# A change to a kernel

A Trainium2 kernel in Tile for eight cores. Each change is traced through the code before it is run; then its result is given, and at the end why.

## The inputs

From the reference program:

~~~python
kernel_name = 'mk_conv_seq_d4_conv_nhwc64_106bd7'
~~~

The reference program's inputs, by name, type and shape, before any split over the cores:

~~~text
x: bfloat16 [4, 64, 64, 64]
L0_conv_Wq: bfloat16 [64, 64]
L0_conv_bq: bfloat16 [64]
L0_conv_Wk: bfloat16 [64, 64]
L0_conv_bk: bfloat16 [64]
L0_conv_Wv: bfloat16 [64, 64]
L0_conv_bv: bfloat16 [64]
L0_conv_gamma: bfloat16 [1]
L1_conv_ln1_g: bfloat16 [64]
L1_conv_ln1_b: bfloat16 [64]
L1_conv_pw1_w: bfloat16 [64, 256]
L1_conv_pw1_b: bfloat16 [256]
L1_conv_dw_w: bfloat16 [3, 3, 1, 256]
L1_conv_dw_b: bfloat16 [256]
L1_conv_sca_w: bfloat16 [128, 128]
L1_conv_sca_b: bfloat16 [128]
L1_conv_pw2_w: bfloat16 [128, 64]
L1_conv_pw2_b: bfloat16 [64]
L1_conv_beta: bfloat16 [1, 1, 1, 64]
L1_conv_ln2_g: bfloat16 [64]
L1_conv_ln2_b: bfloat16 [64]
L1_conv_pw3_w: bfloat16 [64, 256]
L1_conv_pw3_b: bfloat16 [256]
L1_conv_pw4_w: bfloat16 [128, 64]
L1_conv_pw4_b: bfloat16 [64]
L1_conv_gamma: bfloat16 [1, 1, 1, 64]
L3_conv_g_W: bfloat16 [64, 32]
L3_conv_g_b: bfloat16 [32]
L3_conv_phi_W: bfloat16 [64, 32]
L3_conv_phi_b: bfloat16 [32]
L3_conv_theta_W: bfloat16 [64, 32]
L3_conv_theta_b: bfloat16 [32]
L3_conv_w_W: bfloat16 [32, 64]
L3_conv_w_b: bfloat16 [64]
L3_conv_gamma: bfloat16 [64]
L3_conv_beta: bfloat16 [64]
~~~

## The kernel

This version passes the check below. Parts that the changes do not touch are left out, as marked.

~~~python
import numpy as np
import ml_dtypes
import concourse.bass as bass
from concourse import mybir
from concourse.kernels.custom_comms.operand import get_peer_info
from concourse.libnrt import PhysicalAddress, logical_to_physical_core_id
F32 = mybir.dt.float32
BF = mybir.dt.bfloat16
AF = mybir.ActivationFunctionType
ALU = mybir.AluOpType
AX = mybir.AxisListType
G8 = [list(range(8))]
NB = 4
# ... lines 14 to 21 left out
def _consts():
    bf = ml_dtypes.bfloat16
    eye = np.eye(128, dtype=np.float32)
    C = np.eye(64, dtype=np.float32) - 1.0 / 64
    I64 = np.eye(64, dtype=np.float32)
    Z = np.zeros((64, 128), np.float32)
    IC = np.concatenate([I64, C], 1)
    ic = np.zeros((128, 2, 128), np.float32)
    ic[:64, 0] = IC
    ic[64:, 1] = IC
    cb = np.zeros((128, 128), np.float32)
    cb[:64, :64] = C
    cb[64:, 64:] = C
    p2 = np.zeros((128, 36), np.float32)
    p2[0:34, 0:34] = np.eye(34)
    p2[64:98, 0:34] = np.eye(34)
    for g in range(4):
        p2[32 * g:32 * g + 32, 34 + g % 2] = 1.0
    c16 = np.concatenate([eye, ic.reshape(128, 256), cb, p2], 1).astype(bf)
    mk = np.ones((8, 128, 6), np.float32)
    mk[0, 0:64, 0] = 0.0
    mk[7, 64:128, 5] = 0.0
    tap = np.ones((8, 10, 8, 64), np.float32)
    for r in range(8):
        for dh in range(3):
            for dw in range(3):
                t = dh * 3 + dw
                for w in range(8):
                    if not 0 <= 8 * r + w + dw - 1 < 64:
                        tap[r, t, w, :] = 0
                if dh == 0:
# ... lines 53 to 61 stand in the diff
def kernel(tc, ins, outs):
    nc = tc.nc
    V, S, P, T = nc.vector, nc.scalar, nc.gpsimd, nc.tensor
    out = outs[0]
    x = ins["x"]
    c16, mk, tapm, s34 = _consts()
    c16_d = nc.inline_tensor(c16, name="c16t")
    mk_d = nc.inline_tensor(mk, name="mkt")
    tap_d = nc.inline_tensor(tapm, name="tapt")
    s34_d = nc.inline_tensor(s34, name="s34t")
    from contextlib import ExitStack
    with ExitStack() as es:
        cp = es.enter_context(tc.sbuf_pool(name="cp", bufs=1))
        wp = es.enter_context(tc.sbuf_pool(name="wp", bufs=2))
        ep = es.enter_context(tc.sbuf_pool(name="ep", bufs=1))
        pp = es.enter_context(tc.psum_pool(name="pp", bufs=1))
        PID = {nc.sync: nc.sync.partition_id(), S: S.partition_id()}
        ppid = nc.gpsimd.partition_id()
        NE = 8
        Etiles = [ep.tile([128, 4096], BF, name=f"E{i}") for i in range(NE)]
        EPS = [pp.tile([128, 2, 512], F32, name=f"eps{i}") for i in range(2)]
        TPS = [pp.tile([128, 512], F32, name=f"tp{i}") for i in range(4)]
        POOLS = {"E": Etiles, "eps": EPS, "tp": TPS, "nm": []}
        class Slot:
# ... lines 86 to 90 left out
            def f(s, *shape):
# ... lines 92 to 94 left out
                n = int(np.prod(shape))
# ... lines 96 to 98 left out
            def h(s, *shape):
                a = s.t.bitcast(BF)
                n = int(np.prod(shape))
# ... lines 102 to 110 left out
        def N(eng, cost, fn, deps=(), acq=(), rel=(), prio=None, lat=None, mode="f", at=0.0, cnt=None):
# ... lines 112 to 114 left out
            n.acq, n.rel = list(acq), list(rel)
# ... lines 116 to 206 left out
        K = {}
        def load_x(b, engs):
            t = (K[f"xl{b // 2}"] if b % 2 else ctile(f"xl{b // 2}", [128, 10, 64]))[64 * (b % 2):64 * (b % 2) + 64]
            for e, (lo, n, off) in zip(engs, ((1, 8, 0), (0, 1, 63), (9, 1, 8))):
                pid = PID[e]
# ... lines 212 to 214 left out
        def ctile(name, shape, dt=BF):
            if name not in K:
                K[name] = cp.tile(shape, dt, name=name)
            return K[name]
        idt = ctile("idt", [128, 128])
        idb = idt[:]
# ... lines 221 to 226 left out
        load_x(0, (nc.sync, S, nc.sync))
        P.dma_start(out=wqk[:, 0, :], in_=ins["L0_conv_Wq"][:, :])
        P.dma_start(out=wqk[:, 1, :], in_=ins["L0_conv_Wk"][:, :])
        S.dma_start(out=idt[:], in_=c16_d[:, 0:128])
        P.dma_start(out=bq[:], in_=ins["L0_conv_bq"][:].unsqueeze(1))
        for hh in range(2):
            P.dma_start(out=wv[64 * hh:64 * hh + 64, :], in_=ins["L0_conv_Wv"][:, :])
        gam0 = ctile("gam0", [128, 1])
        P.dma_start(out=gam0[:], in_=_pb(ins["L0_conv_gamma"][:], 128))
        P.dma_start(out=bv[:], in_=_pb(ins["L0_conv_bv"][:], 128))
# ... lines 237 to 241 left out
        def ld(name, shape, pieces, eng=None, dt=BF):
            t = K[name] if name in K else ctile(name, shape, dt)
            for o, i in pieces(t):
                if eng is None:
                    N("P", 0.52, lambda o=o, i=i: P.dma_start(out=o, in_=i), prio=3)
# ... lines 247 to 249 left out
        dww = ins["L1_conv_dw_w"]
        H2 = [slice(0, 64), slice(64, 128)]
        L1 = lambda k: ins["L1_conv_" + k]
        ld("w1d", [128, 256], lambda t: [(t[h, :], L1("pw1_w")[:, :]) for h in H2], nc.sync)
        ld("g1d", [128, 1], lambda t: [(t[h, :], L1("ln1_g")[:].unsqueeze(1)) for h in H2])
        ld("dwA", [128, 3, 128], lambda t: [(t[H2[i], :, :], _pb(dww[:, i, 0, 0:128], 64)) for i in range(2)], nc.sync)
        ld("dwB", [128, 3, 128], lambda t: [(t[H2[i], :, :], _pb(dww[:, i + 1, 0, 128:256], 64)) for i in range(2)], nc.sync)
        ld("dwL", [128, 3, 128], lambda t: [(t[H2[0], :, :], _pb(dww[:, 0, 0, 128:256], 64)), (t[H2[1], :, :], _pb(dww[:, 2, 0, 0:128], 64))], nc.sync)
        ld("lnb", [64, 2], lambda t: [(t[:, 0:1], L1("ln1_b")[:].unsqueeze(1)), (t[:, 1:2], L1("ln2_b")[:].unsqueeze(1))])
        ld("rows", [1, 256], lambda t: [(t[:], L1("pw1_b")[:].unsqueeze(0))])
        ld("b3c", [128, 2], lambda t: [(t[:, :], L1("pw3_b")[:].rearrange("(a p) -> p a", a=2))])
        ld("w3d", [128, 256], lambda t: [(t[h, :], L1("pw3_w")[:, :]) for h in H2], nc.sync)
        ld("g2d", [128, 1], lambda t: [(t[h, :], L1("ln2_g")[:].unsqueeze(1)) for h in H2])
        for nm, w in (("mrow", 128), ("taps", 512)):
            V.memset(ctile(nm, [128, w])[:], 0.0)
        ld("mrow", [128, 128], lambda t: [p for hh in range(2) for p in (
            (t[64 * hh:64 * hh + 9, :], dww[:, :, 0, 128 - 128 * hh:256 - 128 * hh].rearrange("a b o -> (a b) o")),
            (t[64 * hh + 9:64 * hh + 10, :], L1("dw_b")[128 - 128 * hh:256 - 128 * hh].unsqueeze(0)))], nc.sync)
        ld("taps", [128, 512], lambda t: [(t[64 * hh:64 * hh + 10, :], tap_d[bass.ds(ppid, 1), :, :].rearrange("a p f -> (a p) f")) for hh in range(2)])
        ld("msk", [128, 6], lambda t: [(t[:], mk_d[bass.ds(ppid, 1), :, :].rearrange("a p f -> (a p) f"))], dt=F32)
        ld("scw", [128, 128], lambda t: [(t[:], L1("sca_w")[:, :])], nc.sync)
        ld("scb", [128, 1], lambda t: [(t[:], L1("sca_b")[:].unsqueeze(1))])
        ld("w24", [128, 2, 64], lambda t: [(t[:, 0, :], L1("pw2_w")[:, :]), (t[:, 1, :], L1("pw4_w")[:, :])], nc.sync)
        ld("bg", [128, 2, 64], lambda t: [(t[:, 0, :], _pb(L1("beta")[0, 0, 0, :], 128)), (t[:, 1, :], _pb(L1("gamma")[0, 0, 0, :], 128))], nc.sync)
        ld("b24", [128, 2, 64], lambda t: [(t[:, 0, :], _pb(L1("pw2_b")[:], 128)), (t[:, 1, :], _pb(L1("pw4_b")[:], 128))])
        ld("wl3", [128, 3, 32], lambda t: [(t[h, i, :], ins[f"L3_conv_{k}_W"][:, :]) for i, k in enumerate(("theta", "phi", "g")) for h in H2], nc.sync)
        ld("tb", [128, 1], lambda t: [(t[32 * g:32 * g + 32, :], ins["L3_conv_theta_b"][:].unsqueeze(1)) for g in range(4)])
# ... lines 277 to 284 stand in the diff
        S.activation(wrm[:], wrm[:], AF.Exp)
        xts = [ctile(f"xt{i}", [128, 32, 64]) for i in range(NB)]
        snds = [ctile("snd", [128, 33, 64])] * 2
        XHs = [ctile(f"XH{i}", [128, 9, 66]) for i in range(2)]
        atts = [ctile(f"att{i}", [128, 128]) for i in range(2)]
        agss = [ctile(f"ags{i}", [128, 264]) for i in range(2)]
        ones = ctile("ones", [1, 16])
        m2s = ctile("m2s", [64, 34], F32)
        misc = ctile("misc", [128, 40], F32)
        chk, ones_f, shf = misc[:, 0:32], misc[:, 32:33], misc[:, 33:34]
        V.memset(ones_f, 1.0)
        V.memset(shf, SHIFT)
        RF = ctile("rf", [128, 8, 1], F32)
        utt = ctile("utt", [128, 512], F32)
        V.memset(utt[:], 0.0)
        w3p = ctile("w3p", [128, 2, 256])
        wtp = ctile("wtp", [128, 2, 128])
        wpg = ctile("wpg", [128, 2, 2, 32])
        V.memset(snds[0][64:128, 32, :], 0.0)
        for i in range(2):
            V.memset(XHs[i][:, :, 0:66:65], 0.0)
            V.memset(atts[i][:], 0.0)
            V.memset(agss[i][:], 0.0)
            V.memset(agss[i][:, 128:264].rearrange("p (k f) -> p k f", k=4)[:, :, 32:33], 1.0)
        V.memset(ones[:], 1.0)
        for t in (m2s, w3p, wtp, wpg):
            V.memset(t[:], 0.0)
        exp_n = {}
        SAFE = [False]
        def fold_qk():
            s1, s2 = Slot("tp"), Slot("tp")
            def f1():
                pt = s1.h(2, 64)
                for i in range(2):
                    T.transpose(pt[0:64, i, :], wqk[:, i, :], idb[0:64, 0:64])
            n = N("T", 0.3, f1, acq=[s1])
            def f2():
                wqkT = ctile("wqkT", [64, 2, 2, 64])
                V.tensor_copy(out=wqkT[:], in_=s1.h(2, 64)[0:64].unsqueeze(2).to_broadcast([64, 2, 2, 64]))
            n = N("V", 0.3, f2, [n], rel=[s1])
            def f3():
                fl = K["wqkT"][:].rearrange("p i d c -> p i (d c)")
                pa = s2.t
                T.matmul(pa[:, 0:128], fl[:, 0, :], fl[:, 1, :], start=True, stop=True)
                T.matmul(pa[:, 128:129], fl[:, 1, :], bq[:], start=True, stop=True)
            n = N("T", 0.2, f3, [n], acq=[s2])
            def f4():
                AA = ctile("AA", [128, 128])
                V.tensor_copy(out=AA[:], in_=s2.t[:, 0:128])
                for t in (wv, bv):
                    V.tensor_scalar(out=t[:], in0=t[:], scalar1=K["gam0"][:, 0:1], scalar2=None, op0=ALU.mult)
                bqk = ctile("bqk", [128, 1], F32)
                V.tensor_copy(out=bqk[:], in_=s2.t[:, 128:129])
            return N("V", 0.3, f4, [n], rel=[s2])
        def prep(b, qk, at):
            cur["prio"] = -0.3
            s = Slot("tp")
            def f():
                pt = s.h(5, 64)
                for j in range(5):
                    T.transpose(pt[:, j, :], XL[b][:, 2 * j:2 * j + 2, :].rearrange("p a c -> p (a c)"), idb[H2[b % 2], H2[b % 2]])
            n = N("T", 0.3, f, acq=[s], at=at)
            def f():
                XT[b] = xts[b]
                XO[b] = ctile(f"xo{b}", [128, 5, 64])
                V.tensor_copy(out=XO[b][:], in_=s.h(5, 64))
            n = N("V", 0.3, f, [n], rel=[s])
            def f():
                bcast(XT[b][:].rearrange("p (r a) h -> p r (a h)", r=8), XO[b][:, 0:4, :].rearrange("p a h -> p (a h)"))
            cps = [N("P", 0.4, f, [n], lat=2.0)]
            qn = []
            for par in range(2):
                s = Slot("tp")
                hs = H2[par]
                def f(par=par, s=s, hs=hs):
                    pq = s.t
                    T.matmul(pq[:, 0:256], K["AA"][hs, :], XO[b][hs, 0:4, :], start=True, stop=True)
                    for i in range(2):
                        T.matmul(pq[:, 256 + 64 * i:320 + 64 * i], XO[b][hs, 2 * i:2 * i + 2, :], wv[hs, :], start=True, stop=True)
# ... lines 364 to 375 left out
                m2 = N("V", 0.2, g, [m1], rel=[s])
# ... lines 377 to 382 left out
        def setup():
# ... lines 384 to 403 left out
            def go():
                lnb9 = ctile("lnb9", [64, 9])
                V.tensor_copy(out=lnb9[:], in_=g["lnb"][:, 0:1].to_broadcast([64, 9]))
                for hh in range(2):
                    V.tensor_scalar(out=w3p[H2[hh], hh, :], in0=g["w3d"][H2[hh], :], scalar1=g["g2d"][H2[hh], 0:1], scalar2=None, op0=ALU.mult)
            n = N("V", 0.5, go, at=AT)
            s = Slot("tp")
            def go():
                pb = s.t
                for hh in range(2):
                    ws = slice(128 - 128 * hh, 256 - 128 * hh)
                    T.matmul(pb[64 * hh:64 * hh + 9, 0:128], g["lnb9"][:], g["w1d"][0:64, ws], start=True, stop=False, skip_group_check=True)
                    T.matmul(pb[64 * hh:64 * hh + 9, 0:128], ones[:, 0:9], g["rows"][:, ws], start=False, stop=True, skip_group_check=True)
                for o in range(2):
                    T.matmul(pb[:, 256 + o:257 + o], g["w3d"][0:64, 128 * o:128 * o + 128], g["lnb"][:, 1:2], start=True, stop=True, skip_group_check=True)
            n = N("T", 0.6, go, [n], acq=[s])
            def go():
                for hh in range(2):
                    V.tensor_tensor(out=g["mrow"][64 * hh:64 * hh + 9, :], in0=s.t[64 * hh:64 * hh + 9, 0:128], in1=g["mrow"][64 * hh:64 * hh + 9, :], op=ALU.mult)
                b3 = ctile("b3", [128, 2], F32)
                V.tensor_tensor(out=b3[:], in0=s.t[:, 256:258], in1=g["b3c"][:], op=ALU.add)
            out_.append(N("V", 0.6, go, [n], rel=[s]))
            def go():
                w24, bg = g["w24"], g["bg"]
                w2f = ctile("w2f", [128, 64], F32)
                V.tensor_tensor(out=w2f[:], in0=w24[:, 0, :], in1=bg[:, 0, :], op=ALU.mult)
                w2m = ctile("w2m", [128, 1], F32)
                V.tensor_reduce(out=w2m[:], in_=w2f[:], axis=AX.X, op=ALU.add)
                V.tensor_scalar(out=w2m[:], in0=w2m[:], scalar1=-1.0 / 64, scalar2=None, op0=ALU.mult)
                w2ic = ctile("w2ic", [128, 128])
                V.tensor_copy(out=w2ic[:, 0:64], in_=w2f[:])
                V.tensor_scalar(out=w2ic[:, 64:128], in0=w2f[:], scalar1=w2m[:, 0:1], scalar2=None, op0=ALU.add)
                w2b = ctile("w2b", [128, 128])
                V.tensor_scalar(out=w2b[:], in0=w2ic[:], scalar1=g["scb"][:, 0:1], scalar2=None, op0=ALU.mult)
                w4g = ctile("w4g", [128, 64])
                V.tensor_tensor(out=w4g[:], in0=w24[:, 1, :], in1=bg[:, 1, :], op=ALU.mult)
                V.tensor_scalar(out=g["scw"][:], in0=g["scw"][:], scalar1=1.0 / 4096, scalar2=None, op0=ALU.mult)
            out_.append(N("V", 1.4, go, at=AT))
            def go():
                b24, bg = g["b24"], g["bg"]
                bf_ = ctile("bf_", [128, 2, 64], F32)
                V.tensor_tensor(out=bf_[:], in0=b24[:], in1=bg[:], op=ALU.mult)
                bm = ctile("bm", [128, 1], F32)
                V.tensor_reduce(out=bm[:], in_=bf_[:, 0, :], axis=AX.X, op=ALU.add)
                V.tensor_scalar(out=bm[:], in0=bm[:], scalar1=-1.0 / 64, scalar2=None, op0=ALU.mult)
                bcen = ctile("bcen", [128, 64], F32)
                V.tensor_scalar(out=bcen[:], in0=bf_[:, 0, :], scalar1=bm[:, 0:1], scalar2=None, op0=ALU.add)
                bx2 = ctile("bx2", [128, 64], F32)
                V.tensor_tensor(out=bx2[:], in0=bf_[:, 0, :], in1=bf_[:, 1, :], op=ALU.add)
            out_.append(N("V", 1.0, go, at=AT))
            def go():
                wl3 = g["wl3"]
                for hh in range(2):
                    hs = H2[hh]
                    V.tensor_copy(out=wtp[hs, hh, :].rearrange("p (g d) -> p g d", g=4), in_=wl3[hs, 0, :].unsqueeze(1).to_broadcast([64, 4, 32]))
                    V.tensor_copy(out=wpg[hs, hh, :, :], in_=wl3[hs, 1:3, :])
# ... lines 460 to 465 stand in the diff
        prev = {"T": None, "S": None}
        bank = {}
        def exp_chunk(key, i, mm, deps, eslot, eview, kw, cost):
            s = Slot("eps")
            n = N("T", 0.27, lambda: mm(s.t), [prev["T"]] + deps, acq=[s] + eslot, prio=0, mode="r", cnt=512)
            prev["T"] = n
            n.is_exp = True
            def f():
                S.activation(eview(), s.t, AF.Exp, **kw())
            m = N("S", cost, f, [n, prev["S"]], rel=[s], prio=0)
            prev["S"] = m
            exp_n[key, i] = m
        def l0_exps(b, p):
            ED[b] = [Slot("E") for _ in range(4)]
# ... lines 480 to 483 left out
            for i in range(16):
                mt, k = i // 4, i % 4
                deps = ([p["q"][0]] if mt < 2 else [p["q"][1]]) + p["tr"]
                if SAFE[0] and k == 0:
                    n = prev["T"]
                    for q in range(4):
                        s = Slot("eps")
                        n = N("T", 0.27, lambda s=s, mt=mt, q=q: energies(s.t, mt, q), [n, prev["S"]] + deps, acq=[s], mode="r")
                        def f(s=s, mt=mt, q=q):
                            if mt == 0 and q == 0:
                                NM["mx"] = wp.tile([128, 4], F32, name="mx0")
                                NM["nb"] = wp.tile([128, 4], F32, name="nb0")
                            V.tensor_reduce(out=NM["mx"][:, q:q + 1], in_=s.t.rearrange("p a n -> p (a n)"), axis=AX.X, op=ALU.max)
                        n = N("V", 1.1, f, [n], rel=[s])
                    def f(mt=mt):
                        V.tensor_reduce(out=NM["nb"][:, mt:mt + 1], in_=NM["mx"][:], axis=AX.X, op=ALU.max, negate=True)
                    nmx = N("V", 0.1, f, [n])
                if SAFE[0]:
# ... lines 502 to 510 left out
        def l3_max(b, dep, nr):
            D = {}
            n = prev["T"]
            for i in range(16):
                nt, kp, rh = i // 4, i // 2 % 2, i % 2
                s = Slot("eps")
                def f(s=s, nt=nt, kp=kp, rh=rh):
                    for kk in range(2):
                        T.matmul(s.t[:, kk, :], TH[b][kp][H2[kk], 128 * nt:128 * nt + 128], AGR[b][H2[kk], 4 * rh:4 * rh + 4, 0:128], start=True, stop=True)
                n = N("T", 0.27, f, [n, prev["S"]] + dep, acq=[s], mode="r")
                def f(s=s, i=i, nt=nt):
                    if i == 0:
                        D["mx"] = wp.tile([128, 4, 4], F32, name="mx3")
                    V.tensor_reduce(out=D["mx"][:, nt, i % 4:i % 4 + 1], in_=s.t.rearrange("p a n -> p (a n)"), axis=AX.X, op=ALU.max)
                n = N("V", 1.1, f, [n], rel=[s])
            def f():
                D["nb"] = wp.tile([128, 4], BF, name="nb3")
                with nc.allow_low_precision("the row maximum rounded to bf16"):
                    V.tensor_reduce(out=D["nb"][:], in_=D["mx"][:], axis=AX.X, op=ALU.max, negate=True)
            n = N("V", 0.1, f, [n])
            s = Slot("tp")
            def f():
                for kk in range(2):
                    for nt in range(4):
                        T.transpose(s.h(4, 128)[64 * kk:64 * kk + 1, nt, :], D["nb"][:, nt:nt + 1], idb)
            n = N("T", 0.5, f, [n], acq=[s], mode="c")
            def f():
                row = nmrow(nr)
                for kk in range(2):
                    V.memset(row[64 * kk:64 * kk + 1, 512:640], 1.0)
                    V.tensor_copy(out=row[64 * kk:64 * kk + 1, 0:512], in_=s.h(512)[64 * kk:64 * kk + 1, :])
# ... lines 542 to 563 left out
        RCV = [ctile(f"rcv{b}", [128, 8, 320]) for b in range(NB)]
# ... lines 565 to 568 left out
        CC = {}
        def open_main():
            CC["es"] = ExitStack()
            outs_ = [t[:] for t in xts + RCV + RM + GR + AG + [MR]]
            CC["cc"] = CC["es"].enter_context(tc.collective(replica_groups=G8, shared_outs=outs_, sems=len(outs_)))
            CC["sems"] = list(CC["cc"].sems)
        def open_final():
            CC["es"].close()
            CC["es"] = ExitStack()
            CC["cc"] = CC["es"].enter_context(tc.collective(replica_groups=G8, shared_outs=[t[:, :, 0:256] for t in RCV] + [RF[:]], sems=NB + 1))
            CC["sems"] = list(CC["cc"].sems)
        def bcast(dst, src, **kw):
            cc, sem = CC["cc"], CC["sems"].pop(0)
            inc = cc.remote_dma_broadcast_einops(dst, src, remote_sem=sem, **(kw or dict(repeat="R p f -> S p R f")))
            cc.wait_inc(sem, inc, acquire=[dst])
# ... lines 584 to 587 left out
        def rsqrt(D, dst, v, n_, tag, n, mask=None):
# ... lines 589 to 609 left out
        def lnorm(D, s, view, n_, out_name, n, rel, mask=None, bias=None):
# ... lines 611 to 634 left out
            def f():
                pt = s.h(2, 128)
                for p in range(2):
                    T.transpose(pt[:, p, :], D[src][:, 2 * p:2 * p + 2, :].rearrange("p a c -> p (a c)"), idb)
# ... lines 639 to 643 left out
        def mid(b, p, setup_nodes, gate):
# ... lines 645 to 658 left out
                    V.tensor_reduce(out=D["st"][:, gs], in_=S0[b][:, gs, :], axis=AX.X, op=ALU.add)
# ... lines 660 to 669 left out
                        def f(k=k, s=s, mt=mt, g=g):
                            for par in range(2):
                                T.matmul(s.t[H2[par], :], D["vs"][:, mt, :], ED[b][mt].t[:, 2048 * par + 512 * k:2048 * par + 512 * k + 512], start=(mt == g[0]), stop=(mt == g[-1]))
# ... lines 673 to 688 left out
            def f():
                bs = snd[:]
                ov = bass.AP(bs.tensor, bs.offset, [list(bs.ap[0]), [256, 8], [1, 320]])
                bcast(rcv[:], ov, rearrange="R p S f -> S p R f")
            n = N("P", 0.3, f, evs, lat=2.35)
            def tree(w):
                def f():
                    V.tensor_tensor(out=rcv[:, 0:w, :], in0=rcv[:, 0:w, :], in1=rcv[:, w:2 * w, :], op=ALU.add)
                return f
            n = chain("V", [(0.73, tree(4)), (0.4, tree(2)), (0.23, tree(1))], n)
            def f():
                D["x1"] = wp.tile([128, 5, 64], BF, name="x1")
                V.tensor_tensor(out=D["x1"][:].rearrange("p a h -> p (a h)"), in0=rcv[:, 0, :], in1=XO[b][:].rearrange("p a h -> p (a h)"), op=ALU.add)
            n_x1 = n = N("V", 0.23, f, [n])
            s = Slot("tp")
            def f(s=s):
                xc1 = s.f(6, 64)
                for half in range(2):
                    for q in range(3):
                        T.matmul(xc1[H2[half], 2 * q:2 * q + 2, :], D["x1"][:, q + 2 * half, :], cb, start=True, stop=True)
# ... lines 709 to 711 left out
            def f(s=s):
                ptr = s.h(5, 128)
                for j in range(5):
                    T.transpose(ptr[:, j, :], D["xh"][:, j:j + 2, :].rearrange("p a c -> p (a c)"), idb)
            n_tr = n = N("T", 0.3, f, [n], acq=[s])
            XH = XHs[b % 2]
            def f(s=s):
                V.tensor_copy(out=XH[:, 0:4, 1:65], in_=s.h(5, 2, 64)[:, 0:4, 0, :])
# ... lines 720 to 728 left out
                def f():
                    T.matmul(so[1].f(8, 64), K["wcL"][0:64, dh, :], XH[0:64, 0:8, dh:dh + 64], start=False, stop=False)
                    T.matmul(so[0].f(8, 64), K["wcL"][64:128, dh, :], XH[64:128, 1:9, dh:dh + 64], start=False, stop=False)
                return f
            def conv(o, w, off, dh):
                def f():
                    T.matmul(so[o].f(8, 64), K[w][:, dh, :], XH[:, off:off + 8, dh:dh + 64], start=False, stop=(dh == 2))
# ... lines 736 to 745 left out
            n0 = n
            def f():
                D["y2s"] = wp.tile([128, 512], BF, name="y2s")
                V.tensor_copy(out=D["y2s"][:], in_=so[1].t)
            n1 = N("V", 0.6, f, [n1], rel=[so[1]])
            def f():
                D["Y"] = wp.tile([128, 512], BF, name="Y")
                D["ysum"] = wp.tile([128, 1], F32, name="ysum")
                V.scalar_tensor_tensor(out=D["Y"][:], in0=so[0].t, scalar=1.0, in1=D["y2s"][:], op0=ALU.mult, op1=ALU.mult, accum_out=D["ysum"][:])
            n = N("V", 0.65, f, [n0, n1], rel=[so[0]])
            def f():
                D["rm"] = RM[b]
                bcast(RM[b][:], D["ysum"][:])
            n = N("P", 0.3, f, [n], lat=1.3)
            def f():
                D["mnb"] = wp.tile([128, 1], BF, name="mnb")
                with nc.allow_low_precision("eight fp32 partial sums to one bf16 matmul operand"):
                    V.tensor_reduce(out=D["mnb"][:], in_=D["rm"][:].rearrange("p r f -> p (r f)"), axis=AX.X, op=ALU.add)
            n = N("V", 0.1, f, [n])
            sx, sp = Slot("tp"), Slot("tp")
            def f():
                T.matmul(sp.t[:, 0:1], K["scw"][:], D["mnb"][:], start=True, stop=True)
# ... lines 768 to 778 left out
            def f():
                D["w2s"] = wp.tile([128, 128], BF, name="w2s")
                V.scalar_tensor_tensor(out=D["w2s"][:], in0=K["w2ic"][:], scalar=sp.t[:, 0:1], in1=K["w2b"][:], op0=ALU.mult, op1=ALU.add)
            n = N("V", 0.2, f, [n], rel=[sp])
            def f():
                for w in range(8):
                    T.matmul(sx.f(4, 128)[H2[w // 4], w % 4, :], D["Y"][:, 64 * w:64 * w + 64], D["w2s"][:], start=False, stop=True, skip_group_check=True)
# ... lines 786 to 788 left out
            def f():
                D["x2"] = wp.tile([128, 4, 64], F32, name="x2")
                V.tensor_tensor(out=D["x2"][:], in0=sx.f(4, 128)[:, :, 0:64], in1=K["bx2"][:].unsqueeze(1).to_broadcast([128, 4, 64]), op=ALU.add)
# ... lines 792 to 795 left out
                def f():
                    osl = slice(128 * o, 128 * o + 128)
                    for w2 in range(2):
                        T.matmul(sz[o].t[:, 256 * w2:256 * w2 + 256], w3p[:, w2, osl], D["xt2"][:].rearrange("p a b -> p (a b)"),
                                 start=True, stop=True, skip_group_check=True)
                return f
            n1 = N("T", 0.29, pw3(1), [n], acq=[sz[1]])
            n0 = N("T", 0.29, pw3(0), [n1], acq=[sz[0]])
            def f():
                D["z2s"] = wp.tile([128, 512], BF, name="z2s")
                V.tensor_scalar(out=D["z2s"][:], in0=sz[1].t, scalar1=K["b3"][:, 1:2], scalar2=None, op0=ALU.add)
            n1 = N("V", 0.6, f, [n1], rel=[sz[1]])
            def f():
                D["Z"] = wp.tile([128, 512], BF, name="Z")
                V.scalar_tensor_tensor(out=D["Z"][:], in0=sz[0].t, scalar=K["b3"][:, 0:1], in1=D["z2s"][:], op0=ALU.add, op1=ALU.mult)
# ... lines 811 to 819 left out
            def f(s=s):
                D["x3"] = wp.tile([128, 4, 64], BF, name="x3")
                V.tensor_tensor(out=D["x3"][:], in0=s.f(4, 64), in1=D["x2"][:], op=ALU.add)
            n_x3 = n = N("V", 0.33, f, [n, n_x2], rel=[s])
            n = tr2(D, "x3", "xt3", n)
            s = Slot("tp")
# ... lines 826 to 832 left out
            n = N("T", 0.25, f, [n], acq=[s])
            def f(s=s):
                D["gs"] = wp.tile([64, 64], F32, name="gs")
                V.tensor_copy(out=D["gs"][:], in_=s.t[0:64, 0:64])
            n = N("V", 0.13, f, [n], rel=[s])
            def f():
                D["gr"] = GR[b]
                bcast(GR[b][:], D["gs"][:])
            n = N("P", 0.3, f, [n], lat=1.7)
            def f():
                D["sc"] = wp.tile([64, 64], F32, name="sc")
                V.tensor_reduce(out=D["sc"][:], in_=D["gr"][:].rearrange("p r f -> p f r"), axis=AX.X, op=ALU.add)
            def g():
                D["nm"] = wp.tile([64, 1], F32, name="nm")
                V.tensor_reduce(out=D["nm"][:], in_=D["sc"][:], axis=AX.X, op=ALU.max, negate=True)
            n = chain("V", [(0.6, f), (0.13, g)], n)
            def f():
                D["ea"] = wp.tile([64, 64], F32, name="ea")
                D["sa"] = wp.tile([64, 1], F32, name="sa")
                S.activation(D["ea"][:], D["sc"][:], AF.Exp, bias=D["nm"][:, 0:1], accum_out=D["sa"][:])
            n = N("S", 0.35, f, [n], prio=-2)
            def f():
                D["ra"] = wp.tile([64, 1], F32, name="ra")
                V.reciprocal(out=D["ra"][:], in_=D["sa"][:])
            def g():
                D["at"] = wp.tile([64, 2, 64], BF, name="at")
                V.tensor_scalar(out=D["at"][:], in0=D["ea"][:].unsqueeze(1).to_broadcast([64, 2, 64]), scalar1=D["ra"][:, 0:1], scalar2=None, op0=ALU.mult)
            n = chain("V", [(0.075, f), (0.15, g)], n)
            s = Slot("tp")
            def f(s=s):
                T.transpose(s.h(64), D["at"][:].rearrange("p a b -> p (a b)"), idb[0:64, 0:64])
            n = N("T", 0.1, f, [n], acq=[s])
            bd = atts[b % 2]
            def f(s=s):
                for h in H2:
                    V.tensor_copy(out=bd[h, h], in_=s.h(64)[h, :])
            n = N("V", 0.2, f, [n], rel=[s])
            s = Slot("tp")
            def f(s=s):
                T.matmul(s.f(256), bd[:], D["x3"][:].rearrange("p a b -> p (a b)"), start=True, stop=True)
            n = N("T", 0.17, f, [n], acq=[s])
# ... lines 874 to 881 stand in the diff
                ppg = s2.t
                for k in range(4):
                    T.matmul(ppg[:, 128 + 32 * k:160 + 32 * k], xt4[:, k % 2, :], wpg[:, k // 2, 1, :], start=True, stop=True, skip_group_check=True)
                for k in range(4):
                    T.matmul(ppg[32 * k:32 * k + 32, 0:128], wpg[:, k // 2, 0, :], xt4[:, k % 2, :], start=True, stop=True, skip_group_check=True)
            n = N("T", 0.5, f, [n], acq=[s2])
            def f():
                for w2 in range(2):
                    T.matmul(s1.t[:, 256 * w2:256 * w2 + 256], wtp[:, w2, :], D["xt4"][:].rearrange("p a b -> p (a b)"), start=True, stop=True, skip_group_check=True)
            n1 = N("T", 0.3, f, [n], acq=[s1])
            def f():
                ags = agss[b % 2]
                ppg = s2.t
                V.tensor_copy(out=ags[:, 0:128], in_=ppg[:, 0:128])
                V.tensor_copy(out=ags[:, 128:264].rearrange("p (k f) -> p k f", k=4)[:, :, 0:32], in_=ppg[:, 128:256].rearrange("p (k f) -> p k f", k=4))
            n = N("V", 0.38, f, [n], rel=[s2])
            def f():
                AGR[b] = AG[b]
                bcast(AG[b][:], agss[b % 2][:])
            n = N("P", 0.3, f, [n], lat=2.25)
            nth = []
            TH[b] = {}
            for v in range(2):
                def f(v=v):
                    TH[b][v] = wp.tile([128, 512], BF, name=f"th{v}")
                    V.tensor_scalar(out=TH[b][v][:], in0=s1.t, scalar1=K["tb"][:, 0:1], scalar2=cst[:, 418 + v:419 + v], op0=ALU.add, op1=ALU.mult)
                nth.append(N("V", 0.66, f, [n1] + gate, rel=[s1] if v else []))
                n1 = nth[-1]
            return [n] + nth, n_x4
        def u3(b):
            cur["prio"] = 6 + 0.1 * b
            sn = Slot("tp")
            D = {}
            if b in UM:
                sm = Slot("tp")
                for i in range(16):
# ... lines 918 to 923 left out
                    n = N("T", 0.27, f, [exp_n[(3, b), i]] + ([n] if i else []), acq=[sm] if i == 0 else [],
                          rel=[EL[b][i // 4]] if i % 4 == 3 else [], mode="c", cnt=512)
                def f():
                    D["ut"] = utt
                    for kk in range(2):
                        V.tensor_copy(out=D["ut"][64 * kk:64 * kk + 34, :], in_=sm.t[64 * kk:64 * kk + 34, :])
                n = N("V", 1.2, f, [n], rel=[sm])
                def f():
                    for nt in range(4):
                        T.matmul(sn.f(4, 34)[:, nt, :], D["ut"][:, 128 * nt:128 * nt + 128], K["p2f"][:, 0:34], start=True, stop=True, skip_group_check=True)
                n = N("T", 1.0, f, [n], acq=[sn])
            else:
                for i in range(0, 16, UG):
                    def f(i0=i):
                        pn = sn.f(4, 34)
                        for i in range(i0, i0 + UG):
                            r, kp = i // 2, i % 2
                            ev = EL[b][i // 4].t.rearrange("p (q n) -> p q n", q=4)[:, i % 4, :].rearrange("p (a n) -> p a n", a=2)
                            for kk in range(2):
                                k = kp + 2 * kk
                                for nt in range(4):
                                    T.matmul(pn[:, nt, :], ev[:, kk, 128 * nt:128 * nt + 128], AGR[b][:, r, 128 + 34 * k:162 + 34 * k],
                                             start=(i == 0 and kk == 0 and nt == 0), stop=(i == 15 and kk == 1), skip_group_check=True)
                    n = N("T", 0.28 * UG, f, [exp_n[(3, b), i + UG - 1]] + ([n] if i else []), acq=[sn] if i == 0 else [],
                          rel=[EL[b][i // 4]] if (i + UG) % 4 == 0 else [])
            def f():
                D["rs"] = chk[:, 16 + 4 * b:20 + 4 * b]
                V.reciprocal(out=D["rs"], in_=sn.f(4, 34)[:, :, 32])
            def g():
                D["y1"] = wp.tile([128, 4, 34], BF, name="y1")
                V.tensor_tensor(out=D["y1"][:], in0=sn.f(4, 34), in1=D["rs"].unsqueeze(2).to_broadcast([128, 4, 34]), op=ALU.mult)
            n_r = n = N("V", 0.08, f, [n])
            n_y = n = N("V", 0.23, g, [n], rel=[sn])
            s = Slot("tp")
            def f(s=s):
                for nt in range(4):
                    T.matmul(s.t[0:34, 0:34], D["y1"][:, nt, :], D["y1"][:, nt, :], start=(nt == 0), stop=(nt == 3))
            n = N("T", 0.2, f, [n], acq=[s])
            def f(s=s):
                V.tensor_tensor(out=m2s[0:34, :], in0=s.t[0:34, 0:34], in1=m2s[0:34, :], op=ALU.add)
            n_m = N("V", 0.1, f, [n], rel=[s])
            s = Slot("tp")
            def f(s=s):
                for nt in range(4):
                    T.transpose(s.h(4, 128)[0:34, nt, :], D["y1"][:, nt, :], idb)
            n = N("T", 0.35, f, [n_y], acq=[s], prio=cur["prio"] + 0.05)
            def f(s=s):
                Y1[b] = ctile(f"yt{b}", [34, 4, 128])
                V.tensor_copy(out=Y1[b][:], in_=s.h(4, 128)[0:34])
            n = N("V", 0.4, f, [n], rel=[s], prio=cur["prio"] + 0.05)
            return n_m, n, n_r
        FLAG = {}
        def flag(rec_nodes, after):
            cur["prio"] = 7
            D = {}
            def f():
                D["ge"] = wp.tile([128, 32], F32, name="ckg", bufs=1)
                V.tensor_scalar(out=D["ge"][:], in0=chk, scalar1=OKLO, scalar2=None, op0=ALU.is_ge)
            def g():
                D["le"] = wp.tile([128, 32], F32, name="ckl", bufs=1)
                D["n"] = wp.tile([128, 1], F32, name="ckn", bufs=1)
                V.scalar_tensor_tensor(out=D["le"][:], in0=chk, scalar=OKHI, in1=D["ge"][:], op0=ALU.is_le, op1=ALU.mult, accum_out=D["n"][:])
            n = N("V", 0.08, f, rec_nodes)
            n = N("V", 0.1, g, [n])
            n = N("P", 0.3, lambda: bcast(RF[:], D["n"][:]), [n, after], lat=1.3)
            def f():
                D["t"] = wp.tile([128, 1], F32, name="ckt", bufs=1)
                V.tensor_reduce(out=D["t"][:], in_=RF[:].rearrange("p r f -> p (r f)"), axis=AX.X, op=ALU.add)
            n = N("V", 0.1, f, [n])
            s = Slot("tp")
            n = N("T", 0.1, lambda: T.matmul(s.t[0:1, 0:1], D["t"][:], ones_f, start=True, stop=True), [n], acq=[s])
            def f():
                FLAG["n"] = ctile("flag", [1, 1], mybir.dt.int32)
                V.tensor_copy(out=FLAG["n"][:], in_=s.t[0:1, 0:1])
            N("V", 0.1, f, [n], rel=[s])
# ... lines 999 to 1005 stand in the diff
                open_final()
            n_b = n = N("P", 0.3, f, ms_nodes, lat=1.0)
            def f():
# ... lines 1009 to 1071 stand in the diff
                        (nc.sync if half == 0 else nc.scalar).dma_start(out=dst[half], in_=RCV[b][64 * half:64 * half + 64, :, 0:256])
            def gather():
                cc, sems = CC["cc"], CC["sems"][:NB]
                for arm in tc.SwitchCoreId([mybir.EngineType.Pool], n=128):
                    r = arm.logical % 8
                    root = PhysicalAddress.from_phys(logical_to_physical_core_id(arm.logical - r), node_id=arm.pa.node_id)
# ... lines 1078 to 1088 stand in the diff
                            cc.wait_inc(sems[b], inc, acquire=[RCV[b][:, :, 0:256]])
# ... lines 1090 to 1096 stand in the diff
                    N("P", 0.3, lambda b=b: spread(b), [nob[b]], lat=1.6)
            else:
                N("P", 1.2, gather, nob, lat=1.6)
            return n_b
        def network(pr, su):
            mids, x4n, un = {}, {}, {}
            for b in range(NB):
                l0_exps(b, pr[b])
            if su is None:
                su = setup()
            for b in range(NB):
                mids[b], x4n[b] = mid(b, pr[b], su, [exp_n[(3, b - 2), 15]] if SAFE[0] and b > 1 else [])
                l3_exps(b, mids[b])
                un[b] = u3(b)
            n = final(*([un[b][i] for b in range(NB)] for i in range(2)), [x4n[b] for b in range(NB)])
            return [un[b][2] for b in range(NB)], n
# ... lines 1113 to 1115 left out
        pr = {b: prep(b, qk, (0.0, 8.0, 11.0, 12.0)[b]) for b in range(NB)}
# ... lines 1117 to 1125 left out
        prev.update(T=None, S=None)
        SAFE[0] = True
        with tc.If(ok < 32768):
            network({b: {"q": [None, None], "v": None, "tr": []} for b in range(NB)}, [])
# ... lines 1130 to 1136 left out
~~~

## The check

Each version is built for the chip and then run in the instruction-level simulator with its race detector on. The run must end, and the outputs must be finite and agree with the reference within bounds. A version can fail by a data race, a semaphore race, a deadlock, NaN or inf, wrong values, a read of memory that it has not written, or a refusal by the build. The simulator fills memory that was never written with NaN and refuses most reads of bytes that still belong to an earlier tile. Tile gives a tile its slot at its first write; tiles of one tag take their slots in the order in which the code first writes them, while other ready work may be reordered; a deadlock over slots is found when the kernel is built.

## Change 1, to the kernel above

~~~diff
--- before.py
+++ after.py
@@ -53,9 +53,7 @@
                     tap[r, t, :, 0] = 0
                 if dh == 2:
                     tap[r, t, :, 63] = 0
-    s34 = np.zeros((34, 2, 34), np.float32)
-    s34[:, 0, :] = 1.0
-    s34[32, 1, :] = 1.0
+    s34 = np.full((34, 34), 1.0 / 16384, np.float32)
     return c16, mk, tap.reshape(8, 10, 512).astype(bf), s34
 def _pb(ap, n):
     return bass.AP(ap.tensor, ap.offset, [[0, n]] + [list(q) for q in ap.ap])
@@ -277,8 +275,9 @@
         wwp16 = ctile("wwp16", [34, 64])
         V.memset(wwp16[:], 0.0)
         nc.sync.dma_start(out=wwp16[0:32, :], in_=ins["L3_conv_w_W"][:, :])
-        ld("gb", [34, 2, 64], lambda t: [(t[:, 0, :], _pb(ins["L3_conv_gamma"][:], 34)), (t[:, 1, :], _pb(ins["L3_conv_beta"][:], 34))])
-        ld("s34t", [34, 2, 34], lambda t: [(t[:], s34_d[:, :, :])], dt=F32)
+        ld("gw", [34, 64], lambda t: [(t[:], _pb(ins["L3_conv_gamma"][:], 34))])
+        ld("be", [128, 64], lambda t: [(t[:], _pb(ins["L3_conv_beta"][:], 128))])
+        ld("s34t", [34, 34], lambda t: [(t[:], s34_d[:, :])], dt=F32)
         p2f = ctile("p2f", [128, 36], F32)
         wrm = ctile("wrm", [128, 1], F32)
         V.memset(wrm[:], 0.0)
@@ -460,6 +459,7 @@
                 V.tensor_copy(out=p2f[:], in_=cst[:, 384:420])
                 wwp = ctile("wwp", [34, 64], F32)
                 V.tensor_copy(out=wwp[:], in_=wwp16[:])
+                V.tensor_copy(out=ctile("wwq", [34, 64], F32)[:], in_=wwp16[:])
             out_.append(N("V", 0.8, go, at=AT))
             return out_
         ED, S0, AGR, TH, X4, Y1 = {}, {}, {}, {}, {}, {}
@@ -874,8 +874,10 @@
             def f(s=s):
                 X4[b] = D["x4"] = ctile(f"x4_{b}", [128, 4, 64])
                 V.tensor_tensor(out=D["x4"][:], in0=s.f(4, 64), in1=D["x3"][:], op=ALU.add)
-            n_x4 = n = N("V", 0.33, f, [n], rel=[s])
+            n = N("V", 0.33, f, [n], rel=[s])
             n = tr2(D, "x4", "xt4", n)
+            n_x4 = N("P", 0.6, lambda: P.tensor_tensor(out=X4[b][:], in0=X4[b][:], in1=K["be"][:].unsqueeze(1).to_broadcast([128, 4, 64]), op=ALU.add), [n])
+            n_x4.late = True
             s1, s2 = Slot("tp"), Slot("tp")
             def f():
                 xt4 = D["xt4"]
@@ -999,7 +1001,6 @@
         def final(ms_nodes, yt_nodes, x4_nodes):
             cur["prio"] = 8
             D = {}
-            wwp, gb = K["wwp16"], K["gb"]
             def f():
                 D["mr"] = MR
                 bcast(MR[:], m2s[:])
@@ -1009,63 +1010,53 @@
                 D["ms"] = wp.tile([34, 34], F32, name="ms")
                 V.tensor_reduce(out=D["ms"][:], in_=D["mr"][0:34].rearrange("p r f -> p f r"), axis=AX.X, op=ALU.add)
             n = N("V", 0.35, f, [n])
-            s = Slot("tp")
-            def f(s=s):
-                T.matmul(s.t[0:34, 0:64], D["ms"][:], K["wwp"][:], start=True, stop=True)
-            n = N("T", 0.3, f, [n], acq=[s])
-            def f(s=s):
-                D["tt"] = wp.tile([34, 2, 64], F32, name="tt")
-                V.tensor_copy(out=D["tt"][:, 0, :], in_=s.t[0:34, 0:64])
-                V.tensor_tensor(out=D["tt"][:, 1, :], in0=s.t[0:34, 0:64], in1=K["wwp"][:], op=ALU.mult)
-            n = N("V", 0.25, f, [n], rel=[s])
-            s = Slot("tp")
-            def f(s=s):
-                p2_ = s.f(2, 64)[0:34]
-                T.matmul(p2_[:, 0, :], K["s34t"][:, 1, :], D["tt"][:, 0, :], start=True, stop=True)
-                T.matmul(p2_[:, 1, :], K["s34t"][:, 0, :], D["tt"][:, 1, :], start=True, stop=True)
-            n = N("T", 0.4, f, [n], acq=[s])
-            def f(s=s):
-                p2_ = s.f(2, 64)[0:34]
-                st = wp.tile([34, 2, 64], F32, name="stt")
-                Nn = 16384.0
-                V.tensor_scalar(out=st[:], in0=p2_, scalar1=1.0 / Nn, scalar2=None, op0=ALU.mult)
-                m2 = wp.tile([34, 64], F32, name="m2t")
-                V.tensor_tensor(out=m2[:], in0=st[:, 0, :], in1=st[:, 0, :], op=ALU.mult)
-                vv = wp.tile([34, 64], F32, name="vvt")
-                V.tensor_tensor(out=vv[:], in0=st[:, 1, :], in1=m2[:], op=ALU.subtract)
-                V.tensor_scalar(out=vv[:], in0=vv[:], scalar1=0.0, scalar2=1e-3, op0=ALU.max, op1=ALU.add)
-                D["st"], D["vv"] = st, vv
-            n = N("V", 0.8, f, [n], rel=[s])
-            def f():
-                D["sd"] = wp.tile([34, 64], F32, name="sdt")
+            def fpre(b, se):
+                T.matmul(se.t[:, b % 2, 0:256], idb, X4[b][:].rearrange("p a c -> p (a c)"), start=True, stop=False, skip_group_check=True)
+            es_ = [Slot("eps"), Slot("eps")]
+            pre = [N("T", 0.2, lambda b=b: fpre(b, es_[b // 2]), [x4_nodes[b], prev["S"]], acq=[es_[b // 2]] if b % 2 == 0 else []) for b in range(NB)]
+            s = Slot("tp")
+            n = N("T", 0.25, lambda s=s: T.matmul(s.t[0:34, 0:64], D["ms"][:], K["wwp"][:], start=True, stop=True), [n], acq=[s])
+            def f1(s=s):
+                V.tensor_scalar(out=K["wwq"][32:33, :], in0=s.t[32:33, 0:64], scalar1=-1.0 / 16384, scalar2=None, op0=ALU.mult)
+            def f2(s=s):
+                D["tt"] = wp.tile([34, 64], F32, name="tt", bufs=1)
+                V.tensor_tensor(out=D["tt"][:], in0=s.t[0:34, 0:64], in1=K["wwq"][:], op=ALU.mult)
+            n = N("V", 0.1, f1, [n])
+            n_m = n = N("V", 0.14, f2, [n], rel=[s])
+            s2 = Slot("tp")
+            n = N("T", 0.25, lambda: T.matmul(s2.t[0:34, 0:64], K["s34t"][:], D["tt"][:], start=True, stop=True), [n], acq=[s2])
+            def f():
+                D["wg"] = wp.tile([34, 64], F32, name="wg", bufs=1)
+                V.tensor_tensor(out=D["wg"][:], in0=K["wwq"][:], in1=K["gw"][:], op=ALU.mult)
+            n_g = N("V", 0.14, f, [n_m])
+            def f():
+                D["vv"] = wp.tile([34, 64], F32, name="vvt", bufs=1)
+                V.tensor_scalar(out=D["vv"][:], in0=s2.t[0:34, 0:64], scalar1=0.0, scalar2=1e-3, op0=ALU.max, op1=ALU.add)
+            n = N("V", 0.12, f, [n], rel=[s2])
+            def f():
+                D["sd"] = wp.tile([34, 64], F32, name="sdt", bufs=1)
                 S.activation(D["sd"][:], D["vv"][:], AF.Sqrt)
-            n = N("S", 1.6, f, [n])
-            def f():
-                st, sd = D["st"], D["sd"]
-                rr = wp.tile([34, 64], F32, name="rrt")
-                V.reciprocal(out=rr[:], in_=sd[:])
-                sc = wp.tile([34, 64], F32, name="sct")
-                V.tensor_tensor(out=sc[:], in0=rr[:], in1=gb[:, 0, :], op=ALU.mult)
-                wsc = wp.tile([34, 64], BF, name="wsc")
-                V.tensor_tensor(out=wsc[:], in0=sc[:], in1=K["wwp"][:], op=ALU.mult)
-                sh = wp.tile([34, 64], F32, name="sht")
-                V.tensor_tensor(out=sh[32:33], in0=st[32:33, 0, :], in1=sc[32:33], op=ALU.mult)
-                V.tensor_tensor(out=wsc[32:33], in0=gb[32:33, 1, :], in1=sh[32:33], op=ALU.subtract)
-                D["wsc"] = wsc
-            n0 = N("V", 1.2, f, [n])
+            n = N("S", 0.3, f, [n])
+            def f():
+                D["wsc"] = wp.tile([34, 64], BF, name="wsc", bufs=1)
+                P.tensor_tensor(out=D["wsc"][:], in0=D["wg"][:], in1=D["sd"][:], op=ALU.divide)
+            n0 = N("P", 0.2, f, [n, n_g])
             nob = []
             for b in range(NB):
-                s = Slot("tp")
-                def f(b=b, s=s):
-                    pf = s.f(4, 64)
+                def f(b=b):
+                    pf = es_[b // 2].t[:, b % 2, 0:256].rearrange("p (a c) -> p a c", a=4)
                     for nt in range(4):
                         w = (nt % 2) * 2 + nt // 2
-                        T.matmul(pf[:, w, :], Y1[b][:, nt, :], D["wsc"][:], start=True, stop=True, skip_group_check=True)
-                n = N("T", 0.25, f, [n0, yt_nodes[b]], acq=[s])
-                def f(b=b, s=s):
-                    D["ob", b] = ctile(f"ob{b}", [128, 256])
-                    V.tensor_tensor(out=D["ob", b][:].rearrange("p (a c) -> p a c", a=4), in0=s.f(4, 64), in1=X4[b][:], op=ALU.add)
-                nob.append(N("V", 0.35, f, [n, x4_nodes[b]], rel=[s]))
+                        T.matmul(pf[:, w, :], Y1[b][:, nt, :], D["wsc"][:], start=False, stop=True, skip_group_check=True)
+                n = N("T", 0.25, f, [n0, yt_nodes[b], pre[b]])
+                def f(b=b):
+                    o = D["ob", b] = RCV[b][:, 0, 0:256] if not SAFE[0] else ctile(f"ob{b}", [128, 256])[:]
+                    i = es_[b // 2].t[:, b % 2, 0:256]
+                    if b % 2:
+                        S.copy(out=o, in_=i)
+                    else:
+                        V.tensor_copy(out=o, in_=i)
+                nob.append(N("S" if b % 2 else "V", 0.36, f, [n]))
             def store(b):
                     for half in range(2):
                         dst = out[b].rearrange("h (r f w) c -> f h r (w c)", r=8, f=2)
@@ -1078,11 +1069,9 @@
                     if r:
                         to = get_peer_info(arm.pa, root)
                         for b in range(NB):
-                            cc.remote_dma(RCV[b][:, r, 0:256], D["ob", b][:], remote_sem=sems[b], pid=to.peer_pid,
+                            cc.remote_dma(RCV[b][:, r, 0:256], D["ob", b], remote_sem=sems[b], pid=to.peer_pid,
                                           routing_id=to.peer_routing_id, dma_engine_mask=to.peer_dma_mask)
                     else:
-                        for b in range(NB):
-                            P.tensor_copy(out=RCV[b][:, 0, 0:256], in_=D["ob", b][:])
                         for b in range(NB):
                             inc = sum(bin(get_peer_info(PhysicalAddress.from_phys(logical_to_physical_core_id(arm.logical + q), node_id=arm.pa.node_id), arm.pa).peer_dma_mask).count("1")
                                       for q in range(1, 8))
@@ -1090,7 +1079,7 @@
                 for b in range(NB):
                     store(b)
             def spread(b):
-                bcast(RCV[b][:, :, 0:256], D["ob", b][:])
+                bcast(RCV[b][:, :, 0:256], D["ob", b])
                 store(b)
             if SAFE[0]:
                 for b in range(NB):
~~~

### Trace

1. The diff in order.
   - `s34` becomes a [34,34] constant of 1/16384.
   - `gb` is split into `gw` [34,64] and `be` [128,64]. `s34t` becomes [34,34] F32.
   - Setup adds `wwq`, an F32 copy of `wwp16`.
   - `mid` adds beta into `X4[b]` on Pool, after `tr2`.
   - `final` opens two `eps` slots, preloads X4 through an identity matmul, shortens the statistics, divides on Pool and accumulates Y1·wsc on top. V copies even b out and S copies odd b.
   - Outside SAFE, `D["ob", b]` becomes `RCV[b][:, 0, 0:256]`. The root arm loses its Pool copy.
   - `remote_dma` and `bcast` now take `D["ob", b]` as an access pattern.

2. Statistics algebra. `s.t[i] = sum_j ms[j,i]·wwp[j]`. Row 32 pairs with the ones column of y1 and gives N·mean, N = 16384. `f1` writes `wwq[32] = -mean`. `f2` gives (Mw)_i·w_i for rows 0..31, N·mean·(-mean) for row 32, and 0 for row 33, because `wwp16` was zeroed and only 0:32 loaded. The `s34t` matmul sums and divides by N, giving E[y²] - mean² on all 34 rows. Max with 0 and adding 1e-3 follow as before. `wg/sd` is w·gamma/sd on rows 0..31 and -mean·gamma/sd on row 32. Beta, once in row 32, now comes from X4. The formula is the old one.

3. Who writes the new names? `gw`, `be` and `s34t` are filled by `ld`. `wwq` is written whole in setup from `wwp16`, then row 32 is overwritten before `f2`, which depends on `f1`. The SAFE network passes `su=[]`, so setup does not run again. Could a stale row 32 be used? No: `f1` rewrites that row before either read, and the other rows never change. Input and output of `f1` both start at partition 32.

4. Beta in place. Does `P.tensor_tensor(out=X4[b][:]...)` change what theta, phi and g see? `tr2(D, "x4", "xt4", n)` comes first and the Pool node depends on its last node, so `xt4` holds X4 without beta, as before. `be` broadcasts to [128,4,64] in SBUF, legal for Pool. The final matmul depends on `x4_nodes[b]`, now that Pool node. The second network writes X4 afresh before adding, so beta is not added twice. The extra bf16 rounding is one step on values already rounded to bf16.

5. PSUM groups. An `eps` tile is [128,2,512] F32, 4096 bytes, two banks. b=0 uses slot 0 bank 0, b=1 slot 0 bank 1, b=2 slot 1 bank 0, b=3 slot 1 bank 1. Does `start=True` for b=1 erase b=0's bits? The Trainium skill's PSUM page limits the clear to the 2 KiB bank of the output, so no. `fpre` covers columns 0:256 on 128 partitions, so every bit that the later matmuls meet is set. For nt = 0,1,2,3, w is 0,2,1,3: disjoint 64-column blocks, each written once with `start=False`. They add to X4 exactly once. Operands are bf16 on both sides, with K=34 for Y1 and `wsc`.

6. Bank collisions. V reads bank 0 while T may write bank 1 of the same slot, and S reads bank 1: different banks. For one bank, T's last matmul precedes the copy through node `[n]`, and Tile adds the semaphore. The previous contents, exp energies, are read by S. `pre` depends on `prev["S"]`, the last exp, so both slots can be free.

7. Slots. `pre[1]` has no `acq` and no edge to `pre[0]`. Could it be placed first and find no tile? Both wait on the last exp; x4 of batch 0 lies far earlier than that of batch 1, and `pre[0]` is created first. The placement rule is in left-out lines. The same holds for b=2 and b=3.

8. The new `eps` slots have no `rel`. In `final` nothing acquires `eps` after them; `flag` uses `tp`. The SAFE network does acquire `eps`. Whether the free list starts anew per network is in left-out lines 112 to 206 and 1117 to 1125. The physical EPS tiles are allocated once and ordered by Tile's own tracking, so nothing printed shows a cycle. This remains a residual risk.

9. Pool divide. `P.tensor_tensor(..., op=ALU.divide)` has F32 SBUF inputs and a bf16 SBUF output of [34,64]; no PSUM operand. The Trainium skill does not say which ALU ops Pool takes, and no printed line contradicts it. `n0` depends on the sqrt and on `n_g`. All 34 partitions of `sd` are written.

10. RCV as staging. In the main path each core writes its own slot 0, columns 0:256. Do peers write there? `remote_dma` targets `RCV[b][:, r, 0:256]` with r = 1..7 on the root only, and no core receives into slot 0. At r=3 the source is local slot 0 and the destination is root slot 3: disjoint bytes. The old readers of RCV are the trees and `x1` in `mid`, finished before `open_final`, which is in the node that `n0` follows through the `ms` chain. In the root the removed Pool copy carried a wait on V's results. Now `cc.wait_inc(... acquire=[RCV[b][:, :, 0:256]])` covers slot 0 too, and gather follows all of `nob`, so the store reads after the V or S write.

11. SAFE path. `bcast(RCV[b][:, :, 0:256], ...)` fills slot 0 from a peer, so staging there would collide. The SAFE branch uses `ctile(f"ob{b}")[:]` instead. `SAFE[0]` is read inside the node function. The flag value tested by the `tc.If` comes from the first network, so that network must already be emitted when `SAFE[0] = True` is reached.

12. Single-buffer tags `tt`, `wg`, `vvt`, `sdt`, `wsc` are each written once per network, with the last readers ahead of the next write; no slot cycle. `S.copy` takes a PSUM source and a bf16 SBUF output, legal; the other copies are equally plain. Space shrinks: four `ob` tiles leave the main path and many double-buffered temporaries go.

13. Weighing. The riskiest new access is the write of `RCV[b][:, 0, 0:256]` inside the final collective, closed by the peers' r = 1..7 destinations and by the `acquire` of the whole slice. The unreleased `eps` slots and the divide on Pool stay as smaller doubts, neither shown to fail. The forecast is a pass.

Verdict before the run: it passes the check (chance of passing: 79 in 100).

### Result

The version was refused by the build.

~~~text
AssertionError: tensor_tensor on nc.gpsimd: divide with in0 dt.float32, in1 dt.float32 and out dt.bfloat16 has no Pool-engine datapath: with a floating-point out the Pool engine runs only pow, or add, subtract and mult on floating-point inputs (neuron-cc: NCC_IBIR766 "the Pool engine only supports pow/add/subtract/mult for float TensorTensor", or NCC_IXCG966 / NCC_IXCG083 when in0 is a 32- or 64-bit integer); use nc.vector.tensor_tensor
~~~

## Trying a fix

The message refuses a `tensor_tensor` on `nc.gpsimd` whose op is divide, with in0 and in1 float32 and out bfloat16. With a floating-point out, a Pool `tensor_tensor` runs only pow, or add, subtract and mult on floating-point inputs. In `final`, `D["wg"]` and `D["sd"]` are F32 tiles and `D["wsc"]` is BF, so the line `P.tensor_tensor(out=D["wsc"][:], in0=D["wg"][:], in1=D["sd"][:], op=ALU.divide)`, added by the change, is that instruction. Step 9 checked only memory and dtypes. The quotient w·gamma/sd must come from an engine that has divide. The message names `nc.vector.tensor_tensor`, which keeps the single instruction, the operands and the rounding. The node must move to V with it. The other added Pool `tensor_tensor`, which puts beta into `X4[b]`, uses add on floating-point inputs and may stay.

~~~diff
--- before.py
+++ after.py
@@ -1040,6 +1040,6 @@
             def f():
                 D["wsc"] = wp.tile([34, 64], BF, name="wsc", bufs=1)
-                P.tensor_tensor(out=D["wsc"][:], in0=D["wg"][:], in1=D["sd"][:], op=ALU.divide)
-            n0 = N("P", 0.2, f, [n, n_g])
+                V.tensor_tensor(out=D["wsc"][:], in0=D["wg"][:], in1=D["sd"][:], op=ALU.divide)
+            n0 = N("V", 0.2, f, [n, n_g])
             nob = []
             for b in range(NB):
~~~

The divide leaves Pool, and both of its SBUF inputs start at partition 0, so the refusal should go. The node still follows the square root and `n_g`, and no tile is added. The build had stopped at this instruction, so later faults may still show: the `eps` slots without `rel`, the staging in `RCV`, or the emission order on V. None is shown by the printed lines, which favours a pass. Chance of passing: 80 in 100.

The patched version stopped with an error in the simulator.

~~~text
concourse.bass_interp.WorkerFailure: Worker process crashed during simulation: 1 (exit code 1), 2 (exit code 1), 3 (exit code 1), 4 (exit code 1), 5 (exit code 1), 6 (exit code 1), 7 (exit code 1), 8 (exit code 1)
Worker 1 raised NotImplementedError: DVE TensorTensor wait:S[Activation_88]>=134 out=[dt.bfloat16@wsc_2043_set:[[64, 34], [1, 64]]] in=[dt.float32@wg_2032_set:[[64, 34], [1, 64]], dt.float32@sdt_2041_set:[[64, 34], [1, 64]]] op=AluOpType.divide  update:S[DVE_88]++1 layer=timed_kernel: divide has no VectorE implementation on trn2 (neuron-cc rejects it); use GpSimd
(The other workers' errors are in this exception's `raised`, and on stderr.)
~~~

### A second try, on top of the first

The first fault is gone: the build's refusal of the Pool divide no longer appears. The first patch fell short, because it trusted the hint towards `nc.vector`. The simulator now stops in all eight workers; worker 1 names the DVE TensorTensor with out `wsc`, inputs `wg` and `sdt`, op divide, and says that divide has no VectorE implementation on trn2. Its hint of GpSimd cannot serve, since the build refused divide there with these floating-point dtypes. Neither engine takes this quotient as one tensor-by-tensor divide. The repair must form 1/sd and multiply, as the kernel did before with `V.reciprocal` and `ALU.mult`. Writing the reciprocal back into `D["sd"]` needs no tile, and nothing else reads that tile. The other printed divisions already use `V.reciprocal`.

~~~diff
--- before.py
+++ after.py
@@ -1040,5 +1040,6 @@
             def f():
                 D["wsc"] = wp.tile([34, 64], BF, name="wsc", bufs=1)
-                V.tensor_tensor(out=D["wsc"][:], in0=D["wg"][:], in1=D["sd"][:], op=ALU.divide)
+                V.reciprocal(out=D["sd"][:], in_=D["sd"][:])
+                V.tensor_tensor(out=D["wsc"][:], in0=D["wg"][:], in1=D["sd"][:], op=ALU.mult)
             n0 = N("V", 0.2, f, [n, n_g])
             nob = []
~~~

Reciprocal and multiply both ran on VectorE in the passing kernel, with F32 inputs and the product written as bf16. The values are positive, at least the square root of 1e-3, so the reciprocal is finite, and Tile orders the two instructions over `sd`. No slot is added. What follows `wsc` may not have run yet: the accumulation onto X4 and the staging in `RCV` could still show a race, though the trace closes both on printed lines. Chance of passing: 85 in 100.

The patched version passed the check.

The run confirms that `V.reciprocal` followed by `ALU.mult` satisfies build and simulator; it was not run on a chip. The fault is cured for the check, with no order added beyond the node's own work. Given up are the single divide and its place on Pool; the product could likely go there, since Pool takes mult, but that is untried. In the first try, "Step 9 checked only memory and dtypes" is false: the step also raised the op and the node's dependencies. Its sentence that the quotient "must come from an engine that has divide" is false too, since a reciprocal and a multiplication form it. The second try says that the trace closes both later doubts "on printed lines"; for the accumulation onto X4 that goes too far, because steps 7 and 8 leave the placement and freeing of the `eps` slots to left-out lines.

## Why change 1 failed

By the build's message, a Pool `tensor_tensor` with a floating-point output takes only pow, or add, subtract and mult on floating-point inputs. By the simulator's message, VectorE has no tensor-by-tensor divide on trn2. Together they leave neither engine for this quotient as a single `tensor_tensor` divide. Before the change, `final` was protected by `V.reciprocal(out=rr[:], in_=sd[:])` and multiplications on VectorE, so no divide was emitted.

On a chip. The build refuses this version, so no program exists and nothing reaches a chip.

The trace in hindsight. Step 9 went wrong. It checked the dtypes, the operand memory and the dependencies, then passed the op with "no printed line contradicts it", which takes the absence of a rule as permission. The printed code offered a cue: the change replaced `V.reciprocal` and multiplications on VectorE with a division on Pool, an op for which no other printed Pool line stands as precedent. Step 13 kept the divide as one of the "smaller doubts" but ranked it below the `RCV` staging.

Step 12 gave one wrong reason for its claim that space shrinks. The `ob` tiles do leave the main path, yet the SAFE network still creates all four through `ctile(f"ob{b}", [128, 256])`, so those bytes remain allocated. The saving comes from the temporaries in `final` that are dropped or become single-buffered, and it outweighs the added `wwq`; `gw` and `be` together take no more than `gb` did.

The unreleased `eps` slots doubted in step 8 also stand in the patched version, so they do not fail this check.

Each message judged the op on one engine only and hinted at the other, and the cure was to change the operation.

To carry over. When a change moves elementwise arithmetic to Pool, check the ALU op together with the input and output dtypes: by the build's message, a `tensor_tensor` there with a floating-point output may be pow, or add, subtract or mult on floating-point inputs, and divide is refused. Check the op on the engine that a message recommends as well: VectorE has no `tensor_tensor` divide on trn2, while `V.reciprocal` and a multiplication pass.
